# A change to a kernel

A Trainium2 kernel in raw Bass for eight cores. Each change is traced through the code before it is run; then its result is given, and at the end why.

## The inputs

From the reference program:

~~~python
kernel_name = 'mk_seq_preln_d1_jaxref_2048_7141a3'
~~~

The reference program's inputs, by name, type and shape, before any split over the cores:

~~~text
L0_attn_x: float32 [1, 16384, 2048]
L0_attn_W: float32 [2048, 2048]
L0_attn_lam_logit: float32 [4]
L0_attn_eta: float32 [4]
L0_attn_gamma: float32 [2048]
L0_attn_beta: float32 [2048]
L0_ffn_SU_ug: float32 [2048]
L0_ffn_SU_dp: float32 [8192]
L0_ffn_Wscale_ug: float32 [16384]
L0_ffn_Wscale_dp: float32 [2048]
L0_ffn_W_up: float32 [8192, 2048]
L0_ffn_W_gate: float32 [8192, 2048]
L0_ffn_W_down: float32 [2048, 8192]
~~~

## The kernel

This version passes the check below. Parts that the changes do not touch are left out, as marked.

~~~python
import numpy as np
import contextlib
import concourse.bass as bass
import concourse.mybir as mybir
from concourse.bass_utils import run_bass_kernel_spmd
F32 = mybir.dt.float32
BF16 = mybir.dt.bfloat16
AF = mybir.ActivationFunctionType
ALU = mybir.AluOpType
NCORE = 8
T = 2048
D = 2048
J = 8192
TC = T // 128
DC = D // 128
JC = J // 128
PREV = (NCORE - 1) * TC
NX = PREV + TC
NB = D // 64
NS = 4 * JC
EPS = 1e-5
# ... lines 22 to 28 stand in the diff
        tiles.append(("O", j))
# ... lines 30 to 32 left out
OWN_AT = [n for n, (kind, _) in enumerate(XTILES) if kind == "O"]
# ... lines 34 to 42 stand in the diff
    xown = nc.dram_tensor("xown", [T, D], F32, kind="ExternalInput")
    wzT = nc.dram_tensor("wzT", [D, D], F32, kind="ExternalInput")
    wug = nc.dram_tensor("wug", [2 * JC, 128, DC * 128], F32, kind="ExternalInput")
    wdn = nc.dram_tensor("wdn", [NB, 128, JC * 64], F32, kind="ExternalInput")
# ... lines 47 to 50 left out
    gammain = nc.dram_tensor("gammain", [1, D], F32, kind="ExternalInput")
    betain = nc.dram_tensor("betain", [1, D], F32, kind="ExternalInput")
# ... lines 53 to 55 left out
    v_dram = nc.dram_tensor("v_dram", [4, 128, JC, 512], BF16, kind="Internal")
    wdh_dram = nc.dram_tensor("wdh_dram", [NB, 128, JC, 64], BF16, kind="Internal")
    top = contextlib.ExitStack()
    def sem(name):
        return top.enter_context(nc.semaphore(name))
    def sb(name, shape, dt=F32):
        return top.enter_context(nc.sbuf_tensor(name, shape, dt))
    def ps(stack, name, shape, dt=F32):
        return stack.enter_context(nc.psum_tensor(name, shape, dt))
# ... lines 65 to 67 left out
    s_p = [sem(f"s_p{i}") for i in range(RING)]
    s_o = [sem("s_o0"), sem("s_o1")]
# ... lines 70 to 79 stand in the diff
    s_x2 = [sem(f"s_x2{i}") for i in range(8)]
    s_y = [sem(f"s_y{i}") for i in range(8)]
    pe_x = sem("pe_x")
    pe_xt = sem("pe_xt")
    pe_z = sem("pe_z")
    pe_cl = sem("pe_cl")
    pe_h = sem("pe_h")
    pe_ut = sem("pe_ut")
    pe_uh = sem("pe_uh")
    pe_gate = sem("pe_gate")
    pe_up = sem("pe_up")
# ... lines 91 to 99 left out
    dv_clm = sem("dv_clm")
    dv_hbn = sem("dv_hbn")
    dv_hmv = sem("dv_hmv")
    dv_hg = sem("dv_hg")
    dv_x2 = sem("dv_x2")
    dv_ut = sem("dv_ut")
    dv_uh = sem("dv_uh")
    dv_bu = sem("dv_bu")
    dv_v = sem("dv_v")
# ... lines 109 to 115 left out
    ac_ex = sem("ac_ex")
# ... lines 117 to 128 stand in the diff
    gp_rs = sem("gp_rs")
    gp_w4 = sem("gp_w4")
    gp_xb = sem("gp_xb")
# ... lines 132 to 134 left out
    h128_s = cpc_s[:, 0:128]
    i128b_s = cpc_s[:, 128:256]
    lnl = sb("lnl", [128, 5])
    nhalf = sb("nhalf", [128, 2])
# ... lines 139 to 146 stand in the diff
    mv = sb("mv", [128, 2 * NX])
    rs = sb("rs", [128, 4])
    rso = sb("rso", [128, TC])
    veps = sb("veps", [128, 2])
    bst = [sb(f"bst{i}", [128, 24]) for i in range(3)]
    vscT = sb("vscT", [128, JC])
# ... lines 153 to 161 stand in the diff
    xb = at("xb", [128, D], BF16, 124 * K)
    z = [at(f"z{j}", [128, D], BF16, (128 + 4 * j) * K) for j in range(TC)]
# ... lines 164 to 174 left out
    dec = [at(f"dec{k}", [128, 128], F32, (148 + k) * K) for k in range(4)]
    cpa_s = at("cpa_s", [128, 10 + PREV], F32, 152 * K)
# ... lines 177 to 218 stand in the diff
        col = 64 + 16 * ("sum", "ssq", "m2", "sqm", "var", "veps", "hrs", "xrs", "nb").index(name) + j
        return mv[:, col:col + 1]
    def wr_mov(i, k):
        return wr[i][:, :].rearrange("p (b c d) -> p b c d", b=8, c=4)[:, :, k, :]
    def wh_product(n, part):
# ... lines 224 to 232 stand in the diff
            pe.wait_ge(s_p[i % RING], 16 * (i // RING + 1))
# ... lines 234 to 237 left out
            pe.matmul(pp[:, 64:68], ones[:, :], w8b[i % 8][:, 4:8],
                      start=False, stop=(i == PREV - 1)).then_inc(pe_x, 1)
        def own_transposes(j, half):
            pe.wait_ge(ac_xb, j + 1)
            if 2 * j + half:
                pe.wait_ge(ac_xt, 2 * j + half)
            for c in range(8 * half, 8 * half + 8):
                ins = pe.transpose(pt[:, (c % 8) * 128:(c % 8 + 1) * 128],
                                   xb[:, c * 128:(c + 1) * 128], i128b_s)
            ins.then_inc(pe_xt, 1)
# ... lines 248 to 290 left out
        for s in range(4):
            for c in range(DC):
                ins = pe.matmul(pcl[s][0:68, :], pppad[:, c * 68:(c + 1) * 68],
# ... lines 294 to 346 stand in the diff
                return
# ... lines 348 to 350 left out
                pe.wait_ge(ac_wh, m - 1)
# ... lines 352 to 393 stand in the diff
                if dq == 0 and quad % 2 == 0:
                    pe.wait_ge(s_vp[quad // 2], 16 * (tb + 1))
                pe.wait_ge(s_wr[n % 8], 16 * (n // 8 + 1))
                for k in range(4):
                    c = quad * 4 + k
                    for t in range(4):
                        ins = pe.matmul(pd[grp % 2][t][:, :],
                                        vb[tb % 2][:, c * 512 + t * 128:c * 512 + (t + 1) * 128],
                                        wr_mov(n % 8, k), start=(c == 0), stop=(c == JC - 1))
                ins.then_inc(pe_q, 1)
    def dve_program(dv):
        steps = [0]
        def step(ins):
            steps[0] += 1
            ins.then_inc(dv_step, 1)
# ... lines 409 to 449 left out
        for n, (kind, i) in enumerate(XTILES):
# ... lines 451 to 460 left out
            ins.then_inc(dv_bn, 1)
# ... lines 462 to 466 left out
        dv.wait_ge(pe_x, PREV)
        dv.tensor_copy(csum[:, :], pp[:, 64:68]).then_inc(dv_cs, 1)
        dv.wait_ge(dv_cs, 1)
        dv.tensor_sub(pppad[:, :].rearrange("p (c m) -> p c m", m=68)[:, :, 64:68],
                      pp[:, 0:64].rearrange("p (c k) -> p c k", k=4),
                      csum[:, :].rearrange("p (o k) -> p o k", o=1).broadcast_to([128, DC, 4])
                      ).then_inc(dv_pp, 1)
# ... lines 474 to 521 stand in the diff
        def wh_op(b, k):
            lvl, sub = k // 2, k % 2
            src = (win, wbp, wbq, wbp, wbq, wbp)[lvl]
            dst = (wbp, wbq, wbp, wbq, wbp, wbf[b % 2])[lvl]
            lo, hi = halves(src, 1 << lvl)
            out = halves(dst, 1 << lvl)[sub]
            if sub == 0:
                if lvl == 0:
                    dv.wait_ge(s_wdn, 16 * (b + 1))
                if lvl == 5 and b >= 2:
                    dv.wait_ge(pe_wh, 8 * (b - 1))
                if b or lvl:
                    dv.wait_ge(dv_bf, 12 * b + 2 * lvl)
                dv.tensor_add(out, lo, hi).then_inc(dv_bf, 1)
            elif lvl == 0:
                dv.tensor_sub(out, lo, hi).then_inc(dv_raw, 1)
                dv.wait_ge(dv_raw, b + 1)
                dv.sem_inc(dv_bf, 1)
            elif lvl == 5:
                dv.tensor_sub(out, lo, hi).then_inc(dv_wh, 1)
                dv.wait_ge(dv_wh, b + 1)
                dv.sem_inc(dv_bf, 1)
# ... lines 544 to 577 stand in the diff
                for k in ((0,), (1,), (2, 3, 4), (5, 6, 7), (8, 9, 10, 11))[m % 5]:
                    wh_op(m // 5, k)
        dv.wait_ge(s_wsd, 16)
        for grp in range(16):
            dq = grp % 4
            dv.wait_ge(pe_q, 16 * (grp + 1))
            for t in range(4):
# ... lines 585 to 587 left out
                dv.tensor_mul(ye[t][:, :], pd[grp % 2][t][:, :],
                              wsd_b[:, dq * 512:(dq + 1) * 512]).then_inc(dv_t, 1)
# ... lines 590 to 594 left out
    def act_program(ac):
        ac.dma_start(out=cpa_s[:, :], in_=cpain[:, :]).then_inc(s_lam, 16)
        ac.dma_start(out=cpc_s[:, :], in_=cpcin[:, :]).then_inc(s_const, 16)
        ac.dma_start(out=cpb_s[:, :], in_=cpbin[:, :]).then_inc(s_const, 16)
        ac.dma_start(out=ex_s[:, :], in_=exin[:, :]).then_inc(s_const, 16)
# ... lines 600 to 629 left out
        def own_z(j, q):
# ... lines 631 to 635 left out
            ac.activation(z[j][:, q * 512:(q + 1) * 512], pz[m % 2][:, :], AF.Identity,
                          scale=rso[:, j:j + 1]).then_inc(ac_z, 1)
        for j in range(TC):
# ... lines 639 to 644 left out
                own_z(j - 1, 3)
# ... lines 646 to 686 stand in the diff
            if m is None:
                return
            b, i = m // 8, m % 8
            ac.wait_ge(pe_wh, m + 1)
            if b >= 2 and i == 0:
# ... lines 692 to 729 stand in the diff
            if n >= 8:
                ac.wait_ge(s_y[n % 8], 16 * (n // 8))
# ... lines 732 to 738 stand in the diff
            tb, dq, t = n // 16, n // 4 % 4, n % 4
            r = (tb * 4 + t) * 128
            ac.wait_ge(dv_y, n + 1)
            ac.dma_start(out=yout[r:r + 128, dq * 512:(dq + 1) * 512],
                         in_=xe[n % 8][:, :]).then_inc(s_y[n % 8], 16)
# ... lines 744 to 747 left out
        for i in range(8):
# ... lines 749 to 786 stand in the diff
                         ).then_inc(s_vp[p], 16)
        def load_wr(n):
            dq, quad = n // 16 % 4, n % 16
# ... lines 790 to 830 stand in the diff
            tb, q = n // 64, n % 64
            sy.wait_ge(pe_q, n - 7)
            load_wr(n)
            if tb < 3 and q >= 16 and q % 4 == 0 and q < 48:
                if tb and q == 16:
                    sy.wait_ge(pe_q, 64 * tb)
                load_v(tb + 1, (q - 16) // 4)
    def pool_program(gp):
        steps = [0]
        def step(ins):
            steps[0] += 1
            ins.then_inc(gp_step, 1)
# ... lines 843 to 863 left out
        for p in range(NX // 2):
# ... lines 865 to 871 left out
            for n in (2 * p, 2 * p + 1):
                if XTILES[n][0] == "O":
                    j = XTILES[n][1]
                    gp.tensor_scalar(rso[:, j:j + 1], r[:, n % 2:n % 2 + 1], -1.0, 1.0, ALU.mult,
                                     ALU.mult).then_inc(gp_rs, 1)
# ... lines 877 to 880 left out
                if i >= 8:
                    gp.wait_ge(pe_x, i - 7)
# ... lines 883 to 885 left out
                gp.tensor_scalar(w8b[i % 8][:, 4:8], w8b[i % 8][:, 0:4], mv[:, 2 * n:2 * n + 1],
                                 1.0, ALU.mult, ALU.mult).then_inc(gp_w4, 1)
                if i >= 3 and i + RING - 3 < PREV:
# ... lines 889 to 907 stand in the diff
            wait_step()
            step(gp.tensor_tensor(stat("sqm", j), stat("m2", j), stat("m2", j), ALU.mult))
# ... lines 910 to 912 left out
            step(gp.tensor_tensor(stat("xrs", j), stat("var", j), nhalf[:, 0:1], ALU.pow))
# ... lines 914 to 926 stand in the diff
                gp.wait_ge(ac_wh, 8 * (b + 1))
                gp.dma_start(out=wdh_dram[b, :, :, :].rearrange("q c d -> q (c d)"),
# ... lines 929 to 936 stand in the diff
# ... lines 937 to 969 left out
    wug = np.ascontiguousarray(np.stack([by_j(W_up), by_j(W_gate)], axis=1)
                               ).reshape(2 * JC, 128, DC * 128)
    wdn = np.ascontiguousarray(W_down.reshape(NB, 64, JC, 128).transpose(0, 3, 2, 1)
                               ).reshape(NB, 128, JC * 64)
# ... lines 974 to 1013 left out
~~~

## The check

Each version is built for the chip and then run in the instruction-level simulator with its race detector on. The run must end, and the outputs must be finite and agree with the reference within bounds. A version can fail by a data race, a semaphore race, a deadlock, NaN or inf, wrong values, a read of memory that it has not written, or a refusal by the build. The simulator fills memory that was never written with NaN and refuses most reads of bytes that still belong to an earlier tile.

## Change 1, to the kernel above

~~~diff
--- before.py
+++ after.py
@@ -22,7 +22,7 @@
 SCALE = 64.0
 RING = 11
 FAR = 5.0e5
-WH0 = 8
+WH0 = 32
 def tile_order():
     tiles = []
     for j in range(TC):
@@ -34,9 +34,37 @@
 PREV_AT = [n for n, (kind, _) in enumerate(XTILES) if kind == "P"]
 PERIOD = 7
 Z_BY = [0, 0, 10, 20, 30, 40, 50, 58]
-SLOTS = [(0, 0), (0, 1), (1, 0), (1, 1), (0, 2), (1, 2), (0, 3), (1, 3)]
-SLOTS += [(jc, g) for jc in range(2, JC) for g in range(4)]
-LAST_SLOT = [max(n for n, s in enumerate(SLOTS) if s[0] == jc) for jc in range(JC)]
+def slot_order():
+    slots, visit_of = [], []
+    visits = []
+    def block(jcs, groups):
+        first = len(visits)
+        visits.extend(jcs)
+        for g in groups:
+            for i, jc in enumerate(jcs):
+                slots.append((jc, g))
+                visit_of.append(first + i)
+    for jc in range(8):
+        block([jc], [0])
+    block([8, 9, 10, 11], [0, 1])
+    block([12, 13, 14, 15], [0, 1, 2])
+    block([0, 1], [1, 2, 3])
+    for jc in range(2, 8):
+        block([jc], [1, 2, 3])
+    for jc in range(8, 12):
+        block([jc], [2, 3])
+        block([jc + 4], [3])
+    for jc in range(16, JC):
+        block([jc], [0, 1, 2, 3])
+    return slots, visit_of, visits
+SLOTS, VISIT_OF, VISITS = slot_order()
+LAST_SLOT = [max(n for n, v in enumerate(VISIT_OF) if v == w) for w in range(len(VISITS))]
+SLOT_OF = {s: n for n, s in enumerate(SLOTS)}
+H_AT = {7: 7, 8: 13, 9: 19, 10: 26, 11: 40, 12: 44, 13: 57, 14: 63, 15: 70}
+T_AT = {1: 23, 2: 61, 3: 99}
+U_AT = {1: 31, 2: 69, 3: 107}
+SQ_AT = {5: 6, 6: 12, 7: 19, 8: 31, 9: 34, 10: 38, 11: 56, 12: 70, 13: 73, 14: 77, 15: 94}
+XH_AT = {5: 9, 6: 15, 7: 21, 8: 33, 9: 36, 10: 41, 11: 59, 12: 72, 13: 75, 14: 79, 15: 97}
 def build_nc():
     nc = bass.Bass("TRN2", target_bir_lowering=False)
     xfull = nc.dram_tensor("xfull", [PREV * 128, D], F32, kind="ExternalInput")
@@ -70,10 +98,10 @@
     s_gb = sem("s_gb")
     s_x = [sem(f"s_x{i}") for i in range(3)]
     s_x2st = [sem(f"s_x2st{i}") for i in range(3)]
-    s_wst = [sem(f"s_wst{i}") for i in range(3)]
+    s_wc = [sem(f"s_wc{i}") for i in range(4)]
     s_wdn = sem("s_wdn")
     s_wdh = [sem("s_wdh0"), sem("s_wdh1")]
-    s_vst = [sem("s_vst0"), sem("s_vst1")]
+    s_vst = [sem(f"s_vst{i}") for i in range(4)]
     s_vp = [sem(f"s_vp{i}") for i in range(8)]
     s_wr = [sem(f"s_wr{i}") for i in range(8)]
     s_wsd = sem("s_wsd")
@@ -117,12 +145,12 @@
     ac_xb = sem("ac_xb")
     ac_xt = sem("ac_xt")
     ac_z = sem("ac_z")
+    ac_h = sem("ac_h")
     ac_sq = sem("ac_sq")
     ac_xh = sem("ac_xh")
     ac_ut = sem("ac_ut")
     ac_uh = sem("ac_uh")
     ac_sil = sem("ac_sil")
-    ac_wc = sem("ac_wc")
     ac_wh = sem("ac_wh")
     gp_lam = sem("gp_lam")
     gp_step = sem("gp_step")
@@ -139,8 +167,6 @@
     bmat = sb("bmat", [128, 128], BF16)
     amat = sb("amat", [68, T], BF16)
     clpad = sb("clpad", [128, 132], BF16)
-    pppad = sb("pppad", [128, DC * 68], BF16)
-    ew = sb("ew", [128, 4 * PREV])
     ones = sb("ones", [128, 128], BF16)
     csum = sb("csum", [128, 4])
     w8b = [sb(f"w8b{i}", [128, 8], BF16) for i in range(8)]
@@ -153,9 +179,12 @@
     wsgT = sb("wsgT", [128, JC])
     suT = sb("suT", [128, DC])
     K = 1024
-    arena = nc.sbuf_base
+    arena = nc.sbuf_base + 4096
     def at(name, shape, dt, off):
         return nc.alloc_sbuf_tensor_at(name, shape, dt, offset=arena + off)
+    ew = at("ew", [128, 4 * PREV], F32, -4096)
+    pppad = at("pppad", [128, DC * 68], BF16, -4096 + 16 * PREV)
+    silb = [at(f"silb{i}", [128, 512], F32, -4096 + 2048 * i) for i in range(2)]
     wz = at("wz", [128, DC * D], BF16, 0)
     ring = [at(f"ring{i}", [128, D], BF16, (64 + 4 * i) * K) for i in range(RING)]
     xo = [at(f"xo{i}", [128, D], F32, (108 + 8 * i) * K) for i in range(2)]
@@ -177,42 +206,54 @@
     lam_s = cpa_s[:, 0:10]
     expo_s = cpa_s[:, 10:10 + PREV]
     uT_s = at("uT_s", [128, DC * T], BF16, 0)
-    hg = at("hg", [128, D], F32, 64 * K)
-    xt = [at(f"xt{i}", [128, D], F32, (72 + 8 * i) * K) for i in range(3)]
+    xt3 = [at("xt0", [128, D], F32, 72 * K), at("xt1", [128, D], F32, 64 * K),
+           at("xt2", [128, D], F32, 48 * K)]
+    xt14 = at("xt14", [128, D], F32, 168 * K)
+    hs = [at(f"hs{i}", [128, D], F32, (80 + 8 * i) * K) for i in range(2)]
     xh = [at(f"xh{i}", [128, D], BF16, (96 + 4 * i) * K) for i in range(4)]
     gam_b = at("gam_b", [128, D], F32, 112 * K)
     bet_b = at("bet_b", [128, D], F32, 120 * K)
-    ubf = at("ubf", [128, DC * 512], BF16, 128 * K)
     clm = at("clm", [68, D], BF16, 192 * K)
+    ubf3 = at("ubf3", [128, DC * 512], BF16, 176 * K)
     win = at("win", [128, JC * 64], F32, 64 * K)
     wbp = at("wbp", [128, JC * 64], BF16, 80 * K)
     wbq = at("wbq", [128, JC * 64], BF16, 88 * K)
     wbf = [at(f"wbf{i}", [128, JC * 64], BF16, (96 + 8 * i) * K) for i in range(2)]
     who = [at(f"who{i}", [128, JC * 64], BF16, (112 + 8 * i) * K) for i in range(2)]
-    wst = [at(f"wst{i}", [128, DC * 128], F32, (144 + 8 * i) * K) for i in range(3)]
-    wcb = [at(f"wcb{i}", [128, DC * 128], BF16, (168 + 4 * i) * K) for i in range(4)]
-    vch = [at(f"vch{i}", [128, T], BF16, (184 + 4 * i) * K) for i in range(2)]
-    silb = [at(f"silb{i}", [128, 512], F32, (192 + 2 * i) * K) for i in range(2)]
+    wcb = [at(f"wcb{i}", [128, 2 * DC * 128], BF16, (128 + 8 * i) * K) for i in range(4)]
+    wcb_3 = at("wcb_3", [128, 2 * DC * 128], BF16, 56 * K)
+    vch = [at(f"vch{i}", [128, 512], BF16, (160 + i) * K) for i in range(4)]
+    vch_0 = [at(f"vch_0{i}", [128, 512], BF16, (32 + i) * K) for i in range(4)]
     vb = [at(f"vb{i}", [128, JC * 512], BF16, (64 - 64 * i) * K) for i in range(2)]
-    wr = [at(f"wr{i}", [128, 8 * 4 * 64], BF16, (128 + 4 * i) * K) for i in range(8)]
-    xe = [at(f"xe{i}", [128, 512], F32, (160 + 2 * i) * K) for i in range(8)]
-    ye = [at(f"ye{i}", [128, 512], F32, (176 + 2 * i) * K) for i in range(4)]
-    wsd_b = at("wsd_b", [128, D], F32, 184 * K)
+    wr = [at(f"wr{i}", [128, 8 * 4 * 64], BF16, (164 + 4 * i) * K) for i in range(8)]
+    xe = [at(f"xe{i}", [128, 512], F32, (128 + 2 * i) * K) for i in range(8)]
+    ye = [at(f"ye{i}", [128, 512], F32, (144 + 2 * i) * K) for i in range(4)]
+    wsd_b = at("wsd_b", [128, D], F32, 152 * K)
     with contextlib.ExitStack() as st:
         pp = ps(st, "pp", [128, 512])
         pt = ps(st, "pt", [128, 1024], BF16)
         pz = [ps(st, f"pz{i}", [128, 512]) for i in range(2)]
-        pcl = [ps(st, f"pcl{i}", [128, 512]) for i in range(4)]
+        pcl_b = [ps(st, f"pcl{i}", [128, 512]) for i in range(4)]
+    pcl = [pcl_b[2], pcl_b[3], pcl_b[0], pcl_b[1]]
     with contextlib.ExitStack() as st:
-        put = [ps(st, f"put{i}", [128, 1024], BF16) for i in range(2)]
-        ph = [ps(st, f"ph{i}", [128, 1024]) for i in range(3)]
+        put = [ps(st, f"put{i}", [128, 1024], BF16) for i in range(8)]
     with contextlib.ExitStack() as st:
         bank = [ps(st, f"bank{i}", [128, 512]) for i in range(8)]
-    puh = [bank[0], bank[1]]
+    pg = [bank[2], bank[4]]
+    pu = [bank[3], bank[5]]
+    ph = [bank[6], bank[7]]
     pw = [bank[0], bank[1]]
-    pg = [bank[6], bank[2], bank[4]]
-    pu = [bank[7], bank[3], bank[5]]
-    pd = [[bank[0], bank[1], bank[2], bank[3]], [bank[4], bank[5], bank[6], bank[7]]]
+    pd = [[bank[0], bank[1], bank[6], bank[7]], [bank[2], bank[3], bank[4], bank[5]]]
+    def u_bank(g, i):
+        return (0, 1, 6, 7)[i % 4] if g == 0 else i % 2
+    def u_of(g, c):
+        return uT_s[:, (16 * g + c) * 512:(16 * g + c + 1) * 512]
+    def xt(j):
+        return xt14 if j == 14 else xt3[j % 3]
+    def wcb_of(v):
+        return wcb_3 if v == 3 else wcb[v % 4]
+    def vch_of(n):
+        return vch_0[n] if n < 4 else vch[n % 4]
     def hmv(j):
         return mv[:, 2 * j:2 * j + 2]
     def stat(name, j):
@@ -224,9 +265,9 @@
         b, k = (n - 7 - WH0) // 5, (n - 7 - WH0) % 5
         return 8 * b + 2 * k + part if 0 <= b < NB and k < 4 else None
     def ut_done(g, p):
-        return (16 * g + 2 * p + 2, 0) if g < 3 else (48 + 2 * (p // 2 + 1), 2 * ((p + 1) // 2))
+        return (16 * g + 2 * p - 6, 8) if g else (2 * (p // 2 + 1), 2 * ((p + 1) // 2))
     def uh_done(g, c):
-        return (16 * g + c + 1, 0) if g < 3 else (48 + c // 2 + 1, (c + 1) // 2)
+        return (16 * g + c - 7, 8) if g else (c // 2 + 1, (c + 1) // 2)
     def pe_program(pe):
         def prev_sums(n):
             i = XTILES[n][1]
@@ -294,53 +335,58 @@
                                 wz[:, c * D + s * 512:c * D + (s + 1) * 512], start=False,
                                 stop=(c == DC - 1))
             ins.then_inc(pe_cl, 1)
-        def h_half(n):
-            j, hh = n // 2, n % 2
-            if n < 2:
-                pe.wait_ge(dv_clm, 2 * hh + 2)
-            if n == 1 or n == 2:
-                pe.wait_ge(dv_clm, 4)
-            if n >= 3:
-                pe.wait_ge(dv_hg, n - 2)
-            for s in range(2):
-                e = slice(hh * 1024 + s * 512, hh * 1024 + (s + 1) * 512)
-                q = slice(s * 512, (s + 1) * 512)
-                pe.matmul(ph[n % 3][:, q], bmat[:, :], z[j][:, e], start=True, stop=False)
-                ins = pe.matmul(ph[n % 3][:, q], amat[:, j * 128:(j + 1) * 128], clm[:, e],
-                                start=False, stop=True)
-            ins.then_inc(pe_h, 1)
-        def u_evacuated(done, sems):
-            for want, s in zip(done, sems):
+        def h_part(j, q):
+            m = 4 * j + q
+            if j == 0:
+                pe.wait_ge(dv_clm, q + 1)
+            if m >= 2:
+                pe.wait_ge(ac_h, m - 1)
+            if j == 5 and q < 2:
+                uh_evacuated(uh_done(0, DC - 1))
+            e = slice(q * 512, (q + 1) * 512)
+            pe.matmul(ph[m % 2][:, :], bmat[:, :], z[j][:, e], start=True, stop=False)
+            pe.matmul(ph[m % 2][:, :], amat[:, j * 128:(j + 1) * 128], clm[:, e],
+                      start=False, stop=True).then_inc(pe_h, 1)
+        def u_evacuated(done):
+            for want, sm in zip(done, (ac_ut, dv_ut)):
                 if want:
-                    pe.wait_ge(s, want)
+                    pe.wait_ge(sm, want)
+        def uh_evacuated(done):
+            for want, sm in zip(done, (ac_uh, dv_uh)):
+                if want:
+                    pe.wait_ge(sm, want)
         def u_transposes(g, p):
             pe.wait_ge(ac_xh, 4 * g + 4)
-            if p >= 2:
-                u_evacuated(ut_done(g, p - 2), (ac_ut, dv_ut))
-            elif g:
-                u_evacuated(uh_done(g - 1, DC - 2 + p), (ac_uh, dv_uh))
+            if g == 0 and p in (2, 3):
+                pe.wait_ge(ac_h, 20)
+            if g and p < 2:
+                uh_evacuated(uh_done(g - 1, DC - 2 + p))
+            back = 2 if g else 4
+            if p >= back:
+                u_evacuated(ut_done(g, p - back))
             for c in (2 * p, 2 * p + 1):
                 for t in range(4):
                     q = (c % 2) * 512 + t * 128
-                    ins = pe.transpose(put[p % 2][:, q:q + 128], xh[t][:, c * 128:(c + 1) * 128],
-                                       i128b_s)
+                    ins = pe.transpose(put[u_bank(g, p)][:, q:q + 128],
+                                       xh[t][:, c * 128:(c + 1) * 128], i128b_s)
             ins.then_inc(pe_ut, 1)
         def u_hadamard(g, c):
-            u_evacuated(ut_done(g, max(c // 2, 6 + c if c < 2 else 0)), (ac_ut, dv_ut))
-            if c >= 2:
-                u_evacuated(uh_done(g, c - 2), (ac_uh, dv_uh))
-            u0 = c * T + g * 512
-            pe.matmul(puh[c % 2][:, :], h128_s, uT_s[:, u0:u0 + 512],
+            back = 2 if g else 4
+            u_evacuated(ut_done(g, max(c // 2, 8 - back + c if c < back else 0)))
+            if c >= back:
+                uh_evacuated(uh_done(g, c - back))
+            pe.matmul(bank[u_bank(g, c)][:, :], h128_s, u_of(g, c),
                       start=True, stop=True).then_inc(pe_uh, 1)
-        for n in range(2 * TC):
-            h_half(n)
-            g = (n - 12) // 8
-            if n % 8 == 4 and n >= 12:
-                for p in range(8):
-                    u_transposes(g, p)
-            if n % 8 == 6 and n >= 14:
-                for c in range(DC):
-                    u_hadamard((n - 14) // 8, c)
+        for j in range(5):
+            for q in range(4):
+                h_part(j, q)
+        for p in range(8):
+            u_transposes(0, p)
+        for c in range(DC):
+            u_hadamard(0, c)
+        for j in (5, 6):
+            for q in range(4):
+                h_part(j, q)
         def wh_matmul(n, part):
             m = wh_product(n, part)
             if m is None:
@@ -352,42 +398,42 @@
             pe.matmul(pw[part][:, :], h128_s, wbf[b % 2][:, i * 512:(i + 1) * 512],
                       start=True, stop=True).then_inc(pe_wh, 1)
         def beside(n, quarter):
-            if n == 2:
-                u_transposes(3, 2 * quarter)
-                u_transposes(3, 2 * quarter + 1)
-            elif n == 3:
-                for c in range(4 * quarter, 4 * quarter + 4):
-                    u_hadamard(3, c)
-            elif quarter % 2:
+            k = 4 * n + quarter
+            for j, first in H_AT.items():
+                if first <= k < first + 4:
+                    h_part(j, k - first)
+            for g in (1, 2, 3):
+                if T_AT[g] <= k < T_AT[g] + 8:
+                    u_transposes(g, k - T_AT[g])
+                if U_AT[g] <= k < U_AT[g] + 8:
+                    u_hadamard(g, 2 * (k - U_AT[g]))
+                    u_hadamard(g, 2 * (k - U_AT[g]) + 1)
+            if quarter % 2:
                 wh_matmul(n, quarter // 2)
-        def ug_products(out, w, g, n, part, done):
+        def ug_products(out, w, i, g, n, part, done):
             for c in range(DC):
-                ins = pe.matmul(out[:, :], wcb[w][:, c * 128:(c + 1) * 128],
-                                uT_s[:, c * T + g * 512:c * T + (g + 1) * 512],
-                                start=(c == 0), stop=(c == DC - 1))
+                ins = pe.matmul(out[:, :], w[:, (16 * i + c) * 128:(16 * i + c + 1) * 128],
+                                u_of(g, c), start=(c == 0), stop=(c == DC - 1))
                 if c == 7:
                     beside(n, 2 * part)
             ins.then_inc(done, 1)
             beside(n, 2 * part + 1)
         for n, (jc, g) in enumerate(SLOTS):
-            r, w = n % 3, 2 * (jc % 2)
-            pe.wait_ge(ac_wc, 4 * jc + 4)
-            if n < 8:
-                pe.wait_ge(dv_bu, 8 * (g + 1))
-            if n < 3:
-                pe.wait_ge(dv_hg, 30 + n)
-            else:
-                pe.wait_ge(dv_v, n - 2)
-            ug_products(pg[r], w + 1, g, n, 0, pe_gate)
-            ug_products(pu[r], w, g, n, 1, pe_up)
+            v = VISIT_OF[n]
+            pe.wait_ge(s_wc[v % 4], 32 * (v // 4 + 1))
+            pe.wait_ge(dv_bu, 8 * (g + 1))
+            if n >= 2:
+                pe.wait_ge(ac_sil, n - 1)
+            ug_products(pg[n % 2], wcb_of(v), 1, g, n, 0, pe_gate)
+            if n >= 2:
+                pe.wait_ge(dv_v, n - 1)
+            ug_products(pu[n % 2], wcb_of(v), 0, g, n, 1, pe_up)
         pe.wait_ge(ac_wh, 8 * NB)
         for grp in range(16):
             tb, dq = grp // 4, grp % 4
-            if grp == 0:
-                pe.wait_ge(dv_v, NS - 2)
-            elif grp == 1:
+            if grp == 1:
                 pe.wait_ge(dv_v, NS)
-            else:
+            elif grp:
                 pe.wait_ge(dv_t, 4 * (grp - 1))
             for quad in range(16):
                 n = grp * 16 + quad
@@ -474,48 +520,59 @@
         for s in range(4):
             dv.wait_ge(pe_cl, s + 1)
             dv.tensor_copy(clm[:, s * 512:(s + 1) * 512], pcl[s][0:68, :]).then_inc(dv_clm, 1)
-        def u_butterfly(g, k):
-            lvl, sub = k // 2, k % 2
-            own = uT_s[:, :].rearrange("p (c t) -> p c t", t=T)[:, :, g * 512:(g + 1) * 512]
-            tmp = ubf[:, :].rearrange("p (c t) -> p c t", t=512)
-            src, dst = (own, tmp) if lvl % 2 == 0 else (tmp, own)
-            d = 1 << lvl
-            lo, hi = [src.rearrange("p (a two d) t -> p a two d t", two=2, d=d)[:, :, i, :, :]
-                      for i in range(2)]
-            out = dst.rearrange("p (a two d) t -> p a two d t", two=2, d=d)[:, :, sub, :, :]
-            if k == 0:
-                for want, s in zip(uh_done(g, DC - 1), (ac_uh, dv_uh)):
-                    if want:
-                        dv.wait_ge(s, want)
-            if sub == 0 and (g or k):
-                dv.wait_ge(dv_bu, 8 * g + k)
-            (dv.tensor_sub if sub else dv.tensor_add)(out, lo, hi).then_inc(dv_bu, 1)
-        for j in range(TC):
-            for hh in range(2):
-                dv.wait_ge(pe_h, 2 * j + hh + 1)
-                for s in range(2):
-                    i = 2 * hh + s
-                    ins = dv.bn_stats(bst[j % 2][:, 6 * i:6 * i + 6],
-                                      ph[(2 * j + hh) % 3][:, s * 512:(s + 1) * 512])
+        def u_butterfly(g, first, last):
+            own = uT_s[:, g * 8192:(g + 1) * 8192].rearrange("p (c t) -> p c t", t=512)
+            other = uT_s[:, (g + 1) * 8192:(g + 2) * 8192] if g < 3 else ubf3[:, :]
+            tmp = other.rearrange("p (c t) -> p c t", t=512)
+            for k in range(first, last):
+                lvl, sub = k // 2, k % 2
+                src, dst = (own, tmp) if lvl % 2 == 0 else (tmp, own)
+                d = 1 << lvl
+                lo, hi = [src.rearrange("p (a two d) t -> p a two d t", two=2, d=d)[:, :, i, :, :]
+                          for i in range(2)]
+                out = dst.rearrange("p (a two d) t -> p a two d t", two=2, d=d)[:, :, sub, :, :]
+                if k == 0:
+                    for want, sm in zip(uh_done(g, DC - 1), (ac_uh, dv_uh)):
+                        dv.wait_ge(sm, want)
+                    if g == 1:
+                        for i in range(4):
+                            dv.wait_ge(s_vst[i], 16)
+                    if g == 2:
+                        dv.wait_ge(s_x2st[2], 16 * 4)
+                if sub == 0 and (g or k):
+                    dv.wait_ge(dv_bu, 8 * g + k)
+                (dv.tensor_sub if sub else dv.tensor_add)(out, lo, hi).then_inc(dv_bu, 1)
+        def h_sums(j):
+            for q in range(4):
+                dv.wait_ge(ac_h, 4 * j + q + 1)
+                ins = dv.bn_stats(bst[j % 2][:, 6 * q:6 * q + 6],
+                                  hs[j % 2][:, q * 512:(q + 1) * 512])
             ins.then_inc(dv_hbn, 1)
             dv.wait_ge(dv_hbn, j + 1)
             dv.bn_aggr(hmv(j), bst[j % 2][:, :]).then_inc(dv_hmv, 1)
+        def x2_of(j):
             if j == 0:
                 dv.wait_ge(s_gb, 32)
             dv.wait_ge(dv_hmv, j + 1)
-            for hh in range(2):
-                half = slice(hh * 1024, (hh + 1) * 1024)
-                dv.scalar_tensor_tensor(hg[:, half], ph[(2 * j + hh) % 3][:, :], hmv(j)[:, 0:1],
-                                        gam_b[:, half], ALU.subtract, ALU.mult).then_inc(dv_hg, 1)
+            dv.scalar_tensor_tensor(hs[j % 2][:, :], hs[j % 2][:, :], hmv(j)[:, 0:1],
+                                    gam_b[:, :], ALU.subtract, ALU.mult).then_inc(dv_hg, 1)
             dv.wait_ge(gp_hrs, j + 1)
             dv.wait_ge(gp_xb, j + 1)
-            dv.wait_ge(dv_hg, 2 * j + 2)
-            dv.scalar_tensor_tensor(xt[j % 3][:, :], hg[:, :], stat("hrs", j), xt[j % 3][:, :],
+            dv.wait_ge(dv_hg, j + 1)
+            dv.scalar_tensor_tensor(xt(j)[:, :], hs[j % 2][:, :], stat("hrs", j), xt(j)[:, :],
                                     ALU.mult, ALU.add, accum_out=stat("sum", j)).then_inc(dv_x2, 1)
-            g, part = (j - 6) // 4, (j - 6) % 4
-            if g >= 0 and part < 2:
-                for k in range(4 * part, 4 * part + 4):
-                    u_butterfly(g, k)
+        for j in range(5):
+            h_sums(j)
+            x2_of(j)
+        for p in range(1, 8, 2):
+            dv.wait_ge(pe_ut, p + 1)
+            for c in (2 * p, 2 * p + 1):
+                dv.tensor_scalar(u_of(0, c), put[u_bank(0, p)][:, (c % 2) * 512:(c % 2 + 1) * 512],
+                                 suT[:, c:c + 1], None, ALU.mult).then_inc(dv_ut, 1)
+        for c in range(1, DC, 2):
+            dv.wait_ge(pe_uh, c + 1)
+            dv.tensor_copy(u_of(0, c), bank[u_bank(0, c)][:, :]).then_inc(dv_uh, 1)
+        u_butterfly(0, 0, 8)
         def halves(buf, dist):
             vv = buf[:, :].rearrange("p (g two q) -> p g two q", two=2, q=dist * 64)
             return vv[:, :, 0, :], vv[:, :, 1, :]
@@ -544,34 +601,73 @@
             else:
                 dv.tensor_sub(out, lo, hi).then_inc(dv_bf, 1)
         def v_of(n):
-            jc, g = SLOTS[n]
-            r = n % 3
+            jc, r = SLOTS[n][0], n % 2
             dv.wait_ge(ac_sil, n + 1)
             dv.wait_ge(pe_up, n + 1)
-            if jc >= 2 and g == 0:
-                dv.wait_ge(s_vst[jc % 2], 16 * (jc // 2))
-            dv.scalar_tensor_tensor(vch[jc % 2][:, g * 512:(g + 1) * 512], pu[r][:, :],
-                                    vscT[:, jc:jc + 1], silb[n % 2][:, :],
-                                    ALU.mult, ALU.mult).then_inc(dv_v, 1)
-        for n in range(2):
+            if n == 4:
+                dv.wait_ge(pe_h, 36)
+            if n >= 8:
+                dv.wait_ge(s_vst[n % 4], 16 * (n // 4))
+            dv.scalar_tensor_tensor(vch_of(n)[:, :], pu[r][:, :], vscT[:, jc:jc + 1],
+                                    silb[n % 2][:, :], ALU.mult, ALU.mult).then_inc(dv_v, 1)
+        h_sums(5)
+        x2_of(5)
+        v_of(0)
+        h_sums(6)
+        x2_of(6)
+        v_of(1)
+        h_sums(7)
+        v_of(2)
+        x2_of(7)
+        v_of(3)
+        h_sums(8)
+        v_of(4)
+        x2_of(8)
+        v_of(5)
+        h_sums(9)
+        x2_of(9)
+        v_of(6)
+        h_sums(10)
+        v_of(7)
+        x2_of(10)
+        v_of(8)
+        u_butterfly(1, 0, 2)
+        v_of(9)
+        u_butterfly(1, 2, 5)
+        v_of(10)
+        u_butterfly(1, 5, 8)
+        v_of(11)
+        h_sums(11)
+        v_of(12)
+        x2_of(11)
+        v_of(13)
+        h_sums(12)
+        x2_of(12)
+        v_of(14)
+        h_sums(13)
+        v_of(15)
+        x2_of(13)
+        v_of(16)
+        h_sums(14)
+        x2_of(14)
+        v_of(17)
+        v_of(18)
+        u_butterfly(2, 0, 3)
+        v_of(19)
+        u_butterfly(2, 3, 5)
+        v_of(20)
+        u_butterfly(2, 5, 8)
+        v_of(21)
+        h_sums(15)
+        x2_of(15)
+        for n in range(22, 28):
             v_of(n)
-        for p in range(1, 8, 2):
-            dv.wait_ge(pe_ut, 24 + p + 1)
-            for c in (2 * p, 2 * p + 1):
-                dv.tensor_scalar(uT_s[:, c * T + 1536:c * T + 2048],
-                                 put[1][:, (c % 2) * 512:(c % 2 + 1) * 512],
-                                 suT[:, c:c + 1], None, ALU.mult).then_inc(dv_ut, 1)
-        v_of(2)
-        for c in range(1, DC, 2):
-            dv.wait_ge(pe_uh, 48 + c + 1)
-            dv.tensor_copy(uT_s[:, c * T + 1536:c * T + 2048], puh[1][:, :]).then_inc(dv_uh, 1)
-        v_of(3)
-        for k in range(4):
-            u_butterfly(3, k)
-        v_of(4)
-        for k in range(4, 8):
-            u_butterfly(3, k)
-        for n in range(5, NS):
+        u_butterfly(3, 0, 3)
+        v_of(28)
+        u_butterfly(3, 3, 5)
+        v_of(29)
+        u_butterfly(3, 5, 8)
+        for n in range(30, NS):
             v_of(n)
             m = n - WH0
             if 0 <= m // 5 < NB:
@@ -646,41 +742,38 @@
             for q in range(3):
                 own_z(j, q)
         own_z(TC - 1, 3)
+        def h_out(j, q):
+            ac.wait_ge(pe_h, 4 * j + q + 1)
+            if j >= 2:
+                ac.wait_ge(dv_x2, j - 1)
+            ac.copy(hs[j % 2][:, q * 512:(q + 1) * 512],
+                    ph[(4 * j + q) % 2][:, :]).then_inc(ac_h, 1)
         def u_turned(g, p):
             ac.wait_ge(pe_ut, 8 * g + p + 1)
+            if g:
+                ac.wait_ge(dv_bu, 8 * g)
             for c in (2 * p, 2 * p + 1):
-                ac.activation(uT_s[:, c * T + g * 512:c * T + (g + 1) * 512],
-                              put[p % 2][:, (c % 2) * 512:(c % 2 + 1) * 512], AF.Identity,
-                              scale=suT[:, c:c + 1]).then_inc(ac_ut, 1)
+                ac.activation(u_of(g, c), put[u_bank(g, p)][:, (c % 2) * 512:(c % 2 + 1) * 512],
+                              AF.Identity, scale=suT[:, c:c + 1]).then_inc(ac_ut, 1)
         def u_out(g, c):
             ac.wait_ge(pe_uh, 16 * g + c + 1)
-            ac.copy(uT_s[:, c * T + g * 512:c * T + (g + 1) * 512],
-                    puh[c % 2][:, :]).then_inc(ac_uh, 1)
+            ac.copy(u_of(g, c), bank[u_bank(g, c)][:, :]).then_inc(ac_uh, 1)
         def square(j):
             ac.wait_ge(dv_x2, j + 1)
-            ac.activation(z[j][:, :], xt[j % 3][:, :], AF.Square,
+            if j >= 4:
+                ac.wait_ge(pe_ut, 8 * (j // 4))
+            ac.activation(xh[j % 4][:, :], xt(j)[:, :], AF.Square,
                           accum_out=stat("ssq", j)).then_inc(ac_sq, 1)
         def normalize(j):
             ac.wait_ge(gp_nb, j + 1)
-            ac.activation(xh[j % 4][:, :], xt[j % 3][:, :], AF.Identity, bias=stat("nb", j),
+            ac.activation(xh[j % 4][:, :], xt(j)[:, :], AF.Identity, bias=stat("nb", j),
                           scale=stat("xrs", j)).then_inc(ac_xh, 1)
-        def cast(jc, part):
-            i, h = 2 * jc + part // 2, part % 2
-            ac.wait_ge(s_wst[i % 3], 16 * (i // 3 + 1))
-            if jc < 2:
-                ac.wait_ge(pe_h, 28)
-            else:
-                ac.wait_ge(pe_up, LAST_SLOT[jc - 2] + 1)
-            ac.copy(wcb[i % 4][:, h * 1024:(h + 1) * 1024],
-                    wst[i % 3][:, h * 1024:(h + 1) * 1024]).then_inc(ac_wc, 1)
         def silu(n):
             ac.wait_ge(pe_gate, n + 1)
-            if n < 2:
-                ac.wait_ge(pe_h, 2 * TC)
-            else:
+            if n >= 2:
                 ac.wait_ge(dv_v, n - 1)
             jc = SLOTS[n][0]
-            ac.activation(silb[n % 2][:, :], pg[n % 3][:, :], AF.Silu,
+            ac.activation(silb[n % 2][:, :], pg[n % 2][:, :], AF.Silu,
                           scale=wsgT[:, jc:jc + 1]).then_inc(ac_sil, 1)
         def wh_out(n, part):
             m = wh_product(n, part)
@@ -692,38 +785,54 @@
                 ac.wait_ge(s_wdh[b % 2], 16 * (b // 2))
             ac.mul(who[b % 2][:, i * 512:(i + 1) * 512], pw[part][:, :],
                    1.0 / float(np.sqrt(J))).then_inc(ac_wh, 1)
-        for j in range(TC):
-            square(j)
-            if j >= 4 and j % 4 == 0:
-                for p in range(8):
-                    u_turned(j // 4 - 1, p)
-            if j >= 5 and j % 4 == 1:
-                for c in range(DC):
-                    u_out(j // 4 - 1, c)
-            if j == TC - 2:
-                for part in range(4):
-                    cast(0, part)
-            if j == TC - 1:
-                silu(0)
-                for part in range(4):
-                    cast(1, part)
-            normalize(j)
-        silu(1)
+        def h_chunk(j):
+            for q in range(4):
+                h_out(j, q)
+        h_chunk(0)
+        h_chunk(1)
+        square(0)
+        h_chunk(2)
+        normalize(0)
+        square(1)
+        h_chunk(3)
+        normalize(1)
+        square(2)
+        h_chunk(4)
+        normalize(2)
+        square(3)
+        normalize(3)
         for p in range(0, 8, 2):
-            u_turned(3, p)
-        silu(2)
+            u_turned(0, p)
         for c in range(0, DC, 2):
-            u_out(3, c)
-        for n in range(3, NS):
-            jc, g = SLOTS[n]
+            u_out(0, c)
+        square(4)
+        h_chunk(5)
+        normalize(4)
+        h_chunk(6)
+        def beside(n, quarter):
+            k = 4 * n + quarter
+            for j, first in H_AT.items():
+                if first <= k < first + 4:
+                    h_out(j, k - first)
+            for g in (1, 2, 3):
+                if T_AT[g] <= k < T_AT[g] + 8:
+                    u_turned(g, k - T_AT[g])
+                if U_AT[g] <= k < U_AT[g] + 8:
+                    u_out(g, 2 * (k - U_AT[g]))
+                    u_out(g, 2 * (k - U_AT[g]) + 1)
+            if quarter % 2:
+                wh_out(n, quarter // 2)
+            for j, at_k in SQ_AT.items():
+                if at_k == k:
+                    square(j)
+            for j, at_k in XH_AT.items():
+                if at_k == k:
+                    normalize(j)
+        for n in range(NS):
+            beside(n, 0)
             silu(n)
-            wh_out(n, 0)
-            if n in (6, 7):
-                cast(2, 2 * (n - 6))
-                cast(2, 2 * (n - 6) + 1)
-            elif n >= 8 and jc + 1 < JC:
-                cast(jc + 1, g)
-            wh_out(n, 1)
+            for quarter in (1, 2, 3):
+                beside(n, quarter)
         def load_x2(n):
             tb, dq, t = n // 16, n // 4 % 4, n % 4
             r = (tb * 4 + t) * 128
@@ -732,7 +841,6 @@
             ac.dma_start(out=xe[n % 8][:, :],
                          in_=x2_dram[r:r + 128, dq * 512:(dq + 1) * 512]).then_inc(s_x2[n % 8], 16)
         ac.wait_ge(pe_up, NS)
-        ac.wait_ge(ac_wc, NS)
         for n in range(8):
             load_x2(n)
         for n in range(64):
@@ -749,38 +857,28 @@
             ac.wait_ge(s_y[i], 16 * 8)
     def sp_program(sy):
         for j in range(TC):
-            if j:
-                sy.wait_ge(ac_xb, j)
+            if j >= 2:
+                sy.wait_ge(ac_xb, j - 1)
             sy.dma_start(out=xo[j % 2][:, :],
                          in_=xown[j * 128:(j + 1) * 128, :]).then_inc(s_o[j % 2], 16)
         def load_x(j):
-            sy.dma_start(out=xt[j % 3][:, :],
+            sy.dma_start(out=xt(j)[:, :],
                          in_=xown[j * 128:(j + 1) * 128, :]).then_inc(s_x[j % 3], 16)
-        def load_w(i):
-            if i >= 3:
-                sy.wait_ge(ac_wc, 2 * (i - 2))
-            sy.dma_start(out=wst[i % 3][:, :], in_=wug[i, :, :]).then_inc(s_wst[i % 3], 16)
-        last = PREV - 1
-        sy.wait_ge(s_p[last % RING], 16 * (last // RING + 1))
-        sy.wait_ge(pe_x, PREV - 2)
-        sy.wait_ge(pe_xt, 2 * TC)
-        load_x(0)
-        sy.dma_start(out=gam_b[:, :], in_=gammain[0:1, :].broadcast_to([128, D])).then_inc(s_gb, 16)
-        sy.dma_start(out=bet_b[:, :], in_=betain[0:1, :].broadcast_to([128, D])).then_inc(s_gb, 16)
-        load_x(1)
-        load_x(2)
-        for j in range(TC):
+        def store_x2(j):
             sy.wait_ge(dv_x2, j + 1)
             sy.dma_start(out=x2_dram[j * 128:(j + 1) * 128, :],
-                         in_=xt[j % 3][:, :]).then_inc(s_x2st[j % 3], 16)
-            if j + 3 < TC:
-                sy.wait_ge(s_x2st[j % 3], 16 * (j // 3 + 1))
-                sy.wait_ge(ac_xh, j + 1)
-                load_x(j + 3)
-            if j == TC - 4:
-                sy.wait_ge(pe_h, 20)
-                for i in range(3):
-                    load_w(i)
+                         in_=xt(j)[:, :]).then_inc(s_x2st[j % 3], 16)
+        def reload_x(j):
+            sy.wait_ge(s_x2st[j % 3], 16 * (j // 3))
+            sy.wait_ge(ac_xh, j - 2)
+            load_x(j)
+        def store_v(n):
+            jc, g = SLOTS[n]
+            sy.wait_ge(dv_v, n + 1)
+            sy.dma_start(out=v_dram[g, :, jc, :], in_=vch_of(n)[:, :]).then_inc(s_vst[n % 4], 16)
+        def stored_v(n):
+            for i in range(4):
+                sy.wait_ge(s_vst[i], 16 * ((n - i) // 4 + 1))
         def load_v(tb, p):
             sy.dma_start(out=vb[tb % 2][:, p * 4096:(p + 1) * 4096],
                          in_=v_dram[tb, :, p * 8:(p + 1) * 8, :].rearrange("q c t -> q (c t)")
@@ -790,41 +888,76 @@
             sy.dma_start(out=wr[n % 8][:, :].rearrange("q (b k) -> q b k", b=8),
                          in_=wdh_dram[dq * 8:(dq + 1) * 8, :, quad * 4:(quad + 1) * 4, :]
                          .rearrange("b q c d -> q b (c d)")).then_inc(s_wr[n % 8], 16)
-        load_w(3)
-        for i in range(3):
-            sy.wait_ge(s_x2st[i], 16 * (6 if i == 0 else 5))
-        sy.wait_ge(ac_xh, TC)
-        sy.dma_start(out=win[:, :], in_=wdn[0, :, :]).then_inc(s_wdn, 16)
-        for n in range(NS):
-            if n >= 2 and n % 2 == 0 and n // 2 + 3 < 2 * JC:
-                load_w(n // 2 + 3)
+        last = PREV - 1
+        sy.wait_ge(s_p[last % RING], 16 * (last // RING + 1))
+        sy.wait_ge(pe_x, PREV - 2)
+        sy.wait_ge(pe_xt, 2 * TC)
+        load_x(0)
+        sy.dma_start(out=gam_b[:, :], in_=gammain[0:1, :].broadcast_to([128, D])).then_inc(s_gb, 16)
+        sy.dma_start(out=bet_b[:, :], in_=betain[0:1, :].broadcast_to([128, D])).then_inc(s_gb, 16)
+        sy.wait_ge(pe_x, PREV)
+        load_x(1)
+        sy.wait_ge(pe_cl, 4)
+        load_x(2)
+        for j in range(6):
+            store_x2(j)
+            reload_x(j + 3)
+        store_v(0)
+        store_x2(6)
+        store_v(1)
+        reload_x(9)
+        store_v(2)
+        store_x2(7)
+        store_v(3)
+        reload_x(10)
+        store_v(4)
+        store_x2(8)
+        store_v(5)
+        reload_x(11)
+        store_x2(9)
+        store_v(6)
+        reload_x(12)
+        store_v(7)
+        store_x2(10)
+        store_v(8)
+        reload_x(13)
+        sy.wait_ge(pe_h, 48)
+        load_x(14)
+        for n in range(9, 14):
+            store_v(n)
+        store_x2(11)
+        store_v(14)
+        store_x2(12)
+        store_v(15)
+        store_x2(13)
+        store_v(16)
+        reload_x(15)
+        store_x2(14)
+        for n in range(17, 22):
+            store_v(n)
+        store_x2(15)
+        for n in range(22, NS):
+            store_v(n)
+            if n == 27:
+                sy.wait_ge(s_x2st[0], 16 * 6)
+                sy.wait_ge(s_x2st[1], 16 * 5)
+                sy.wait_ge(ac_xh, TC)
+                sy.dma_start(out=win[:, :], in_=wdn[0, :, :]).then_inc(s_wdn, 16)
             m = n - WH0
             if m >= 0 and m % 5 == 2 and m // 5 + 1 < NB:
                 sy.wait_ge(dv_raw, m // 5 + 1)
                 sy.dma_start(out=win[:, :], in_=wdn[m // 5 + 1, :, :]).then_inc(s_wdn, 16)
-            if n == 182:
+            if n == 202:
                 sy.wait_ge(s_wdh[0], 16 * NB // 2)
                 sy.wait_ge(s_wdh[1], 16 * NB // 2)
-                for m in range(4):
-                    load_wr(m)
-            if n >= 184 and n % 8 == 0:
-                p = (n - 184) // 8
-                if p < 5:
-                    sy.wait_ge(s_vst[0], 16 * 20)
-                    sy.wait_ge(s_vst[1], 16 * 20)
-                    load_v(0, p)
-            if n == 208 or n == 240:
-                p = 5 if n == 208 else 6
-                sy.wait_ge(s_vst[0], 16 * 4 * (p + 1))
-                sy.wait_ge(s_vst[1], 16 * 4 * (p + 1))
+                for i in range(8):
+                    load_wr(i)
+            if 206 <= n <= 230 and n % 4 == 2:
+                p = (n - 206) // 4
+                stored_v(SLOT_OF[(8 * p + 7, 0)])
                 load_v(0, p)
-        sy.wait_ge(ac_wc, NS)
-        for m in range(4, 8):
-            load_wr(m)
-        sy.wait_ge(s_vst[0], 16 * 32)
-        sy.wait_ge(s_vst[1], 16 * 32)
+        stored_v(NS - 1)
         load_v(0, 7)
-        sy.wait_ge(dv_v, NS)
         sy.wait_ge(ac_sil, NS)
         sy.dma_start(out=wsd_b[:, :], in_=wsdpin[0:1, :].broadcast_to([128, D])).then_inc(s_wsd, 16)
         for n in range(8, 256):
@@ -889,19 +1022,14 @@
                     load_prev(i + RING - 3)
         def add_beta(j):
             gp.wait_ge(s_x[j % 3], 16 * (j // 3 + 1))
-            gp.tensor_tensor(xt[j % 3][:, :], xt[j % 3][:, :], bet_b[:, :],
-                             ALU.add).then_inc(gp_xb, 1)
-        gp.wait_ge(s_gb, 32)
-        add_beta(0)
-        add_beta(1)
-        for j in range(TC):
+            gp.tensor_tensor(xt(j)[:, :], xt(j)[:, :], bet_b[:, :], ALU.add).then_inc(gp_xb, 1)
+        def h_deviation(j):
             gp.wait_ge(dv_hmv, j + 1)
             step(gp.tensor_scalar(stat("veps", j), hmv(j)[:, 1:2], EPS, 1.0, ALU.add, ALU.mult))
             wait_step()
             gp.tensor_tensor(stat("hrs", j), stat("veps", j), nhalf[:, 0:1],
                              ALU.pow).then_inc(gp_hrs, 1)
-            if j + 2 < TC:
-                add_beta(j + 2)
+        def x2_deviation(j):
             gp.wait_ge(ac_sq, j + 1)
             step(gp.tensor_scalar(stat("m2", j), stat("sum", j), 1.0 / D, 1.0, ALU.mult, ALU.mult))
             step(gp.tensor_scalar(stat("var", j), stat("ssq", j), 1.0 / D, EPS, ALU.mult, ALU.add))
@@ -914,13 +1042,81 @@
             wait_step()
             gp.tensor_scalar(stat("nb", j), stat("m2", j), stat("xrs", j), -1.0, ALU.mult,
                              ALU.mult).then_inc(gp_nb, 1)
+        def load_w(v):
+            if v == 0 or v == 1:
+                gp.wait_ge(pe_h, 8 * v + 8)
+            elif v == 2:
+                gp.wait_ge(pe_h, 24)
+            elif v == 3:
+                gp.wait_ge(pe_cl, 4)
+            else:
+                gp.wait_ge(pe_up, LAST_SLOT[v - 4] + 1)
+            if v == 7:
+                gp.wait_ge(pe_h, 32)
+            for i in range(2):
+                gp.dma_start(out=wcb_of(v)[:, i * 2048:(i + 1) * 2048],
+                             in_=wug[2 * VISITS[v] + i, :, :]).then_inc(s_wc[v % 4], 16)
+        gp.wait_ge(s_gb, 32)
+        add_beta(0)
+        for j in range(4):
+            h_deviation(j)
+            add_beta(j + 1)
+            x2_deviation(j)
+        load_w(0)
+        load_w(1)
+        load_w(3)
+        h_deviation(4)
+        add_beta(5)
+        x2_deviation(4)
+        load_w(2)
+        h_deviation(5)
+        add_beta(6)
+        load_w(4)
+        x2_deviation(5)
+        h_deviation(6)
+        add_beta(7)
+        load_w(5)
+        x2_deviation(6)
+        h_deviation(7)
+        add_beta(8)
+        load_w(6)
+        x2_deviation(7)
+        h_deviation(8)
+        add_beta(9)
+        load_w(7)
+        load_w(8)
+        h_deviation(9)
+        load_w(9)
+        add_beta(10)
+        h_deviation(10)
+        load_w(10)
+        x2_deviation(8)
+        load_w(11)
+        x2_deviation(9)
+        x2_deviation(10)
+        add_beta(11)
+        h_deviation(11)
+        load_w(12)
+        add_beta(12)
+        load_w(13)
+        x2_deviation(11)
+        h_deviation(12)
+        add_beta(13)
+        load_w(14)
+        h_deviation(13)
+        add_beta(14)
+        load_w(15)
+        h_deviation(14)
+        x2_deviation(12)
+        x2_deviation(13)
+        x2_deviation(14)
+        add_beta(15)
+        h_deviation(15)
+        x2_deviation(15)
         for n in range(NS):
-            jc, g = SLOTS[n]
-            if n == LAST_SLOT[jc]:
-                gp.wait_ge(dv_v, n + 1)
-                gp.dma_start(out=v_dram[:, :, jc, :].rearrange("b q t -> q b t"),
-                             in_=vch[jc % 2][:, :].rearrange("q (b t) -> q b t", b=4)
-                             ).then_inc(s_vst[jc % 2], 16)
+            v = VISIT_OF[n] + 4
+            if n == LAST_SLOT[VISIT_OF[n]] and 16 <= v < len(VISITS):
+                load_w(v)
             m = n - 11 - WH0
             if m >= 0 and m % 5 == 0 and m // 5 < NB:
                 b = m // 5
@@ -929,8 +1125,8 @@
                              in_=who[b % 2][:, :]).then_inc(s_wdh[b % 2], 16)
         gp.wait_ge(s_wdh[0], 16 * NB // 2)
         gp.wait_ge(s_wdh[1], 16 * NB // 2)
-        gp.wait_ge(s_vst[0], 16 * 32)
-        gp.wait_ge(s_vst[1], 16 * 32)
+        for i in range(4):
+            gp.wait_ge(s_vst[i], 16 * NS // 4)
     blk = top.enter_context(nc.Block())
     blk.tensor(pe_program)
     blk.vector(dve_program)
~~~

### Trace

1. Hunks in order.
- `WH0` goes 8→32; `SLOTS` is rebuilt with `VISIT_OF`, `VISITS` and the `*_AT` tables.
- Semaphores: `s_wc` ×4 replaces `s_wst`/`ac_wc`; `s_vst` 2→4; `ac_h` is new.
- SBUF: `ew`, `pppad`, `silb` go into 4096 bytes ahead of the arena; new `xt3`, `xt14`, `hs`, `ubf3`, `wcb`, `wcb_3`, `vch`, `vch_0`; `wr`, `xe`, `ye`, `wsd_b` move.
- PSUM: `pcl` is permuted; `put`, `ph`, `pg`, `pu`, `pd` are remapped.
- PE: quarter-width `h_part`, turning and Hadamard work spread by `beside`.
- DVE: `h_sums`, `x2_of` and butterflies interleaved with `v_of`.
- ACT: `h_out` fills `hs`; casts are gone.
- SP: the `xo` wait is looser; v stores come here.
- Pool: weights arrive by casting DMA, `load_w`.

2. Slots. Visits 0-7 give n=0..7 (g0). Jc 8-11 give n=8..15, g1 starting at 12. Jc 12-15 give n=16..27, g2 starting at 24. Then n=28..33, 34..51, 52..63, and 192 more up to 255: 256 slots, 80 visits. Butterflies 1, 2, 3 end before `v_of(11)`, `v_of(21)`, `v_of(30)`; PE first needs them at n=12, 24, 32. This closes.

3. Space. `ew` is 4·112·4 = 1792 bytes and `pppad` 16·68·2 = 2176, together 3968, inside 4096. They leave the ordinary allocation as 4096 is added: net 128 bytes. The top stays at arena+196K (`clm`, `wr[7]`). `silb` covers both after `pe_cl`, since ACT reaches `silu` only after `pe_h`. Closed.

4. PSUM. The first stack puts `pcl_b` on banks 4-7, so `pcl[0]`, `pcl[1]` are banks 6, 7, exactly `ph`. `h_part(0,0)` waits `dv_clm` 1 and `h_part(0,1)` waits 2, so both are evacuated. Group 0 turns on 0, 1, 6, 7; `p in (2, 3)` waits `ac_h` 20. `h_part(5, q<2)` waits for `uh_done(0,15)` = (8,8). Gate reuse waits `ac_sil` n-1, up reuse `dv_v` n-1. Wh products on 0, 1 begin at n=39, after U_AT[3] ends at k=114 (n=28). Closed.

5. Weights. Each visit issues two DMAs on one semaphore and PE waits for both: `32 * (v // 4 + 1)`. Visit 4 waits `pe_up` 1, so visit 0 was consumed. Visits 0, 1, 2 overlie z0-1, z2-3, z4-5 and wait `pe_h` 8, 16, 24; visit 7 overlies z6-7 and waits 32. The fp32→bf16 cast goes through Pool, the issuer that the Trainium skill's DMA page requires. Closed.

6. Could Pool deadlock? `load_w(2)` needs `pe_h` 24, hence `ac_h` 22. ACT runs `square(4)`, `h_chunk(5)` first, needing `dv_x2` 5, whose Pool inputs precede `load_w(2)`. `load_w(9)` needs `pe_up` 6, hence `dv_v` 5; DVE has run `v_of(5)` before `x2_of(10)`, which needs `h_deviation(10)`. `load_w(11)` needs `pe_up` 8; `normalize(9)` sits at k=36, n=9. No cycle in these.

7. `xo`: load j now waits `ac_xb` j-1, so ACT has cast tile j-2, the buffer's previous occupant. Whether the DVE statistics of j-2 are also finished depends on left-out lines; no verdict is drawn.

8. v stores. `store_v(n)` does `.then_inc(s_vst[n % 4], 16)`. Buffers: `vch_of(n)` is `vch_0[n]` for n<4, `vch[n % 4]` later. So slots 1 and 5 use different buffers but the same `s_vst[1]`. `v_of` waits only `if n >= 8`. Is store 5 ordered behind store 1's completion? SP issues `store_v(1)`, `reload_x(9)`, `store_v(2)`, ..., `store_v(5)`; its waits in between are `dv_v`, `dv_x2`, `s_x2st`, `ac_xh`, none on `s_vst`. No. Both can be in flight.

9. Who waits in between? `u_butterfly(1, 0, 2)` runs after `v_of(8)` with `for i in range(4): dv.wait_ge(s_vst[i], 16)`, to protect `vch_0` at 32K..36K, which is the butterfly's `tmp` (group 2, 32K..48K). For i=0, `v_of(8)` has already waited 32, both stores. For i=1, 2, 3 DVE waits for the value 32 only in `v_of(9)`, `v_of(10)`, `v_of(11)`, later. So 16 on `s_vst[1]` may be made of increments of stores 1 and 5 mixed. The Trainium skill's DMA page says that completion is not FIFO per issuing engine and that two DMAs in flight sharing one semaphore let a wait pass early. This is a wait that different increments can meet.

10. Is the same pattern repeated with `xt14`? `load_x(14)` increments `s_x[2]`, as does load 11. Before, the shared buffer separated them. Now load 14 waits `pe_h` 48 only, hence `ac_h` 46 and `dv_x2` 10, not `gp_xb` 12. Pool's `add_beta(11)` waits `s_x[2]` 64, which loads 11 and 14 may both feed. ACT's `normalize(10)` (k=41) needs `x2_deviation(10)`, which precedes `add_beta(11)`, so it does not order it either. Likewise stores 11 and 14 share `s_x2st[2]`; butterfly 2 waits 64 for `xt2`. Both stay open.

11. Removed waits. The old SP block waited all three `s_x2st`, with 16·5 for index 2. The new block at n==27 waits indices 0 and 1 only. The printed waits on `s_x2st[2]` are `reload_x` (at most 48, j=11) and butterfly 2 (64). Store 14 makes 80, and no printed line waits for it. It reads 168K..176K, where `load_wr(1)`, `load_wr(2)` write at n=202, and it writes the `x2_dram` rows that `load_x2` reads on ACT's queue. This is an unordered DMA pair in SBUF and in DRAM, a data race much later than step 9.

12. The rest. `load_x(14)` overlies z10-11 and waits `pe_h` 48. `ubf3` overlies z12-15 and is used after `h_sums(15)`. `vch` overlies z8, and `v_of(4)` waits `pe_h` 36. Later v stores are ordered: `v_of(n)` waits for store n-4, so `stored_v` is unambiguous. These close.

13. Weighing. Steps 9 and 10 leave waits that increments of two unordered DMAs can satisfy, the first near slot 8; step 11 adds an unwaited store, met from slot 202 on. The order is missing in the code on every schedule, though SP issue in program order makes actual corruption unlikely. The forecast is a failure reported as a semaphore race at the shared `s_vst` or `s_x` semaphores, with a data race on store 14 as the runner-up. A pass would need the checker to treat one queue's DMAs as completing in order.

Verdict before the run: it fails with a semaphore race (chance of passing: 33 in 100).

### Result

The version passed the check. It also gave the right result on a Trainium2 chip.

## Why change 1 passed

A near version failed with a data race:

~~~text
PsumBankConflict: PSUM bank conflict (core 0): PE WRITE(bank6) and the earlier Activation READ(bank6) both use PSUM bank 6, partitions 0-31, and nothing orders them: the earlier instruction is Activation instruction #175 and engine PE is only synchronized with Activation instructions through #173.
Prior Instruction I-23104 : ACT TensorCopy out=[dt.bfloat16@uT_s_89_set+7168:[[32768, 128], [1, 512]]] in=[dt.float32@bank6_set:[[512, 128], [1, 512]]]  update:S[ac_uh]++1
[cut]
~~~

From that version to this one:

~~~diff
--- before.py
+++ after.py
@@ -64,6 +64,6 @@
 T_AT = {1: 23, 2: 61, 3: 99}
 U_AT = {1: 31, 2: 69, 3: 107}
-SQ_AT = {5: 6, 6: 12, 7: 19, 8: 25, 9: 30, 10: 37, 11: 56, 12: 70, 13: 73, 14: 77, 15: 94}
-XH_AT = {5: 9, 6: 15, 7: 21, 8: 28, 9: 33, 10: 40, 11: 59, 12: 72, 13: 75, 14: 79, 15: 97}
+SQ_AT = {5: 6, 6: 12, 7: 19, 8: 31, 9: 34, 10: 38, 11: 56, 12: 70, 13: 73, 14: 77, 15: 94}
+XH_AT = {5: 9, 6: 15, 7: 21, 8: 33, 9: 36, 10: 41, 11: 59, 12: 72, 13: 75, 14: 79, 15: 97}
 def build_nc():
     nc = bass.Bass("TRN2", target_bir_lowering=False)
@@ -343,5 +343,5 @@
                 pe.wait_ge(ac_h, m - 1)
             if j == 5 and q < 2:
-                u_evacuated(uh_done(0, DC - 1))
+                uh_evacuated(uh_done(0, DC - 1))
             e = slice(q * 512, (q + 1) * 512)
             pe.matmul(ph[m % 2][:, :], bmat[:, :], z[j][:, e], start=True, stop=False)
@@ -1086,12 +1086,12 @@
         load_w(7)
         load_w(8)
-        x2_deviation(8)
         h_deviation(9)
+        load_w(9)
         add_beta(10)
-        load_w(9)
-        x2_deviation(9)
         h_deviation(10)
         load_w(10)
+        x2_deviation(8)
         load_w(11)
+        x2_deviation(9)
         x2_deviation(10)
         add_beta(11)
~~~

The near version broke at PSUM bank 6; banks 6 and 7 pass from group 0's Hadamard products to `ph`. `h_part(5, 0)` is m = 20, so it writes `ph[0]`, bank 6. The last product there is c = 14 (`u_bank` gives 6 for c % 4 = 2), copied out by ACT.

`uh_evacuated(uh_done(0, DC - 1))` waits for `ac_uh` 8 and `dv_uh` 8, which are all the copies.

The near version called `u_evacuated` with the same (8, 8). That waits on `ac_ut` and `dv_ut`, which PE had already passed in `u_hadamard`. Its message fits: the ACT copy writes offset 7168 = 14·512, so c = 14, and it updates `ac_uh`. PE was synchronized only through #173, which matches c = 10, the copy that `u_hadamard(0, 15)` waits for through `uh_done(0, 11)` = (6, 6). The PE write is `h_part(5, 0)`: it is PE's next write of bank 6, and the one after it, `h_part(5, 2)`, waits for `ac_h` 21, which ACT increments only after that copy. The other lines that differ only reorder ACT and Pool work of later tiles. The deciding rule is the message's: two engines on one PSUM bank and partitions need an order. The PSUM page of the Trainium skill says the same of bank × quadrant.

The shared DMA semaphores hold too, because a later full count on the same queue is waited for first.

The trace in hindsight. Steps 8, 9, 10, 11 and 13 went wrong. Step 8 says that stores 1 and 5 can both be in flight, but `reload_x(10)`, which SP runs before `store_v(5)`, waits `s_x2st[1]` 48, including x2 store 7, issued after v store 1. Step 6 has one wrong count: `pe_up` 6 needs `dv_v` 4, not 5, and its conclusion stands. Step 9 saw that `v_of(8)` waits `s_vst[0]` 32 before `u_butterfly(1, 0, 2)`, but assumed that only a wait on `s_vst[1]` could settle store 1. That is exactly stores 0 and 4, since store 8 needs `v_of(8)`. Store 4 follows stores 1 to 3 on SP's queue, all 128 partitions, hence 16 engines each. By the DMA page, an increment lands after every earlier write of its engine, so the count of 16 is already store 1's.

Step 10's "only" is false: `reload_x(13)` first waits `s_x2st[1]` 64, including store 10, issued after load 11. Likewise `reload_x(15)` waits for store 12, issued after store 11, before store 14 goes out.

Step 11 is false as well: `sy.wait_ge(s_x2st[0], 16 * 6)` includes store 15, issued after store 14 on the same queue. The cited warning about mixed counts needs both DMAs in flight at once.

To carry over. When DMAs from one queue share a semaphore, look for an earlier full-count wait on a later DMA of that queue which uses the same 16 engines before calling the count ambiguous. When a PSUM bank changes use, check that the waits reach the bank's last reader, for example through the semaphore that it increments.
